# A change to a kernel

A Trainium2 kernel in raw Bass. Each change is traced through the code before it is run; then its result is given, and at the end why.

## The inputs

From the reference program:

~~~python
kernel_name = 'mk_decoder_postln_d2_seqx_r8_0e399c'
~~~

The reference program's inputs, by name, type and shape:

~~~text
x: float32 [4, 256, 128]
ctx_1024: float32 [4, 64, 128]
fside_BxSxS2_0: float32 [4, 256, 64]
mask_BxSxS2_ff0: float32 [4, 256, 64]
L0_attn_Wq: float32 [128, 128]
L0_attn_bq: float32 [128]
L0_attn_Wk: float32 [128, 128]
L0_attn_bk: float32 [128]
L0_attn_Wv: float32 [128, 128]
L0_attn_bv: float32 [128]
L0_attn_Wo: float32 [128, 128]
L0_attn_bo: float32 [128]
L0_attn_et_gate: float32 [1, 1, 1]
L0_attn_is_gate: float32 [1, 1, 1]
L0_attn_time_bias: float32 [1, 1, 500]
L0_xattn_Wq: float32 [128, 128]
L0_xattn_bq: float32 [128]
L0_xattn_Wk: float32 [128, 128]
L0_xattn_bk: float32 [128]
L0_xattn_Wv: float32 [128, 128]
L0_xattn_bv: float32 [128]
L0_xattn_Wo: float32 [128, 128]
L0_xattn_bo: float32 [128]
L0_ffn_router_w: float32 [8, 128]
L0_ffn_w1: float32 [8, 256, 128]
L0_ffn_w2: float32 [8, 128, 256]
L1_attn_Wq: float32 [128, 256]
L1_attn_Wk: float32 [128, 256]
L1_attn_Wv: float32 [128, 128]
L1_attn_Wo: float32 [128, 128]
L1_attn_lambda_q1: float32 [8]
L1_attn_lambda_k1: float32 [8]
L1_attn_lambda_q2: float32 [8]
L1_attn_lambda_k2: float32 [8]
L1_attn_gamma: float32 [128]
L1_attn_beta: float32 [128]
L1_xattn_Wq: float32 [128, 128]
L1_xattn_Wk: float32 [128, 128]
L1_xattn_Wv: float32 [128, 128]
L1_xattn_gate: float32 [1, 16, 1, 1]
L1_xattn_ln_g: float32 [128]
L1_xattn_ln_b: float32 [128]
L1_xattn_Wp: float32 [128, 128]
L1_xattn_bp: float32 [128]
L1_ffn_sg_w: float32 [256, 128]
L1_ffn_su_w: float32 [256, 128]
L1_ffn_sd_w: float32 [128, 256]
L1_ffn_router_w: float32 [8, 128]
L1_ffn_routing_bias: float32 [8]
L1_ffn_wg: float32 [8, 256, 128]
L1_ffn_wu: float32 [8, 256, 128]
L1_ffn_wd: float32 [8, 128, 256]
~~~

## The kernel

This version passes the check below. Parts that the changes do not touch are left out, as marked.

~~~python
from contextlib import ExitStack
import concourse.bass as bass
from concourse import mybir
F32 = mybir.dt.float32
BF16 = mybir.dt.bfloat16
U32 = mybir.dt.uint32
ACT = mybir.ActivationFunctionType
ALU = mybir.AluOpType
AX = mybir.AxisListType
P = 128
B, T, D = 4, 256, 128
TC = 64
H, HD = 16, 8
QT = T // P
E, HID = 8, 256
HH = HID // P
STRIP = 32
G4 = P // STRIP
NPROD = 6
KPART = (0, 0, 1, 0, 2, 1)
QPART = (0, 1, 0, 2, 0, 1)
SROWS = NPROD * HD
# ... lines 23 to 29 stand in the diff
TOP = -1.0
KINDS = ("a0", "x0", "f0", "d1", "x1", "f1")
UNITS = [(kind, b) for kind in KINDS for b in range(B)]
HEADS = {"a0": H, "x0": H, "d1": 2 * H, "x1": H}
KEYS = {"a0": T, "x0": TC, "d1": T, "x1": TC + T}
ATT = [u for u, (k, _) in enumerate(UNITS) if k[0] != "f"]
ORDER_A = {u: n for n, u in enumerate(ATT)}
# ... lines 37 to 42 left out
def b_items(kind, g):
    s0 = G4 * g
    if kind == "x0":
        return [("c", s0), ("c", s0 + 2)]
    if kind == "x1":
        return [("c", s0), ("c", s0 + 2)] + [("s", s0 + j) for j in range(G4)]
    return [("s", s0 + j) for j in range(G4)]
def groups(kind):
    return HEADS[kind] // G4
# ... lines 52 to 134 stand in the diff
    items = len(a_items(UNITS[u][0]))
    return items * n // m, items * (n + 1) // m
class Banks:
    def __init__(self, ctx, nc):
        self.full = [ctx.enter_context(nc.semaphore(f"bank{i}_full")) for i in range(8)]
        self.free = [ctx.enter_context(nc.semaphore(f"bank{i}_free")) for i in range(8)]
        self.uses = [0] * 8
        self.place = {}
        self.turn = {}
    def take(self, pe, key, pool):
        t = self.turn.get(pool, 0)
        self.turn[pool] = t + 1
        i = pool[t % len(pool)]
        n = self.uses[i]
        self.uses[i] = n + 1
        self.place[key] = (i, n)
        if n:
            pe.wait_ge(self.free[i], n)
        return i
    def await_full(self, eng, key):
        i, n = self.place[key]
        eng.wait_ge(self.full[i], n + 1)
        return i
    def await_read(self, eng, key):
        i, n = self.place[key]
        eng.wait_ge(self.free[i], n + 1)
POOL_A, POOL_B, POOL_O, POOL_M = (0, 1), (2, 3), (4, 5), (6, 7)
def decoder(nc, I, out):
    with ExitStack() as ctx:
        def sb(name, shape, dt=F32):
            return ctx.enter_context(nc.sbuf_tensor(name, shape, dt))
        def sem(name):
            return ctx.enter_context(nc.semaphore(name))
        banks = Banks(ctx, nc)
        PS = ctx.enter_context(nc.psum_tensor("PS", [P, 8, 512], F32))
# ... lines 170 to 178 left out
        W = {}
# ... lines 180 to 189 left out
        cols = {n: sb("c_" + n, [P, 1]) for n in ("a0_q", "a0_k", "x0_q", "x0_k")}
# ... lines 191 to 206 left out
        fst = PR[0:TC, 10:12, :].rearrange("p x (b t) -> p (x b) t", t=T)
        hid = [sb(f"hid{i}", [P, 3 * QT * T // 2]) for i in range(2)]
        bias_np, bias_tp = (h[:, :].bitcast(BF16).rearrange("p (c t) -> p c t", c=3) for h in hid)
        sig = sb("sig", [P, 3 * B * QT * TC // 2])
        fsp = sig[:, :].bitcast(BF16).rearrange("p (b c t) -> p b c t", b=B, c=3)
        fstp = sb("fstp", [TC, B, 3, T], BF16)
        xT = sb("xT", [P, B, T])
# ... lines 214 to 220 stand in the diff
        qp = sb("qp", [P, 3, 2 * T], BF16)
        kp = sb("kp", [P, 3, 2 * T], BF16)
        QS = sb("QS", [P, 2, 2 * H, T], BF16)
        KS = sb("KS", [P, 2, 2 * H * T], BF16)
        VX = sb("VX", [P, 2, 3, H, STRIP])
        v0 = sb("v0", [P, B, D])
        mx = sb("mx", [P, 2, 2 * H])
        mf = sb("mf", [2 * H, T])
        mr = sb("mr", [2 * H, T])
        mp = sb("mp", [2 * H, 3, T], BF16)
        OR = sb("OR", [P, 8, T])
        on = sb("on", [P, QT, D])
# ... lines 233 to 238 left out
        st = sb("st", [P, 6])
# ... lines 240 to 250 left out
        in_first = sem("in_first")
        in_a0 = sem("in_a0")
        in_cross = sem("in_cross")
        in_rest = sem("in_rest")
        late_in = sem("late_in")
        ext_done = sem("ext_done")
        win_in = sem("win_in")
        consts = sem("consts")
        zeroed = sem("zeroed")
        cleared = sem("cleared")
        ones_in = sem("ones_in")
        bias_sum = sem("bias_sum")
        setup_v = sem("setup_v")
        lam_sums = sem("lam_sums")
        act_set = sem("act_set")
# ... lines 266 to 272 stand in the diff
        qp_out = sem("qp_out")
        kp_out = sem("kp_out")
        qs_in = sem("qs_in")
        ks_in = sem("ks_in")
        mp_ready = sem("mp_ready")
        m_in = sem("m_in")
        on_ready = sem("on_ready")
        mix_out = sem("mix_out")
        mix_in = sem("mix_in")
        var_ready = sem("var_ready")
        rstd_ready = sem("rstd_ready")
        rt_in = sem("rt_in")
        rt_exp = sem("rt_exp")
        stored = sem("stored")
        ks_view = [KS[:, par, :] for par in range(2)]
        def kstack(u):
            kind, _ = UNITS[u]
            n = KEYS[kind]
            return ks_view[ORDER_A[u] % 2][:, 0:HEADS[kind] * n].rearrange("p (s t) -> p s t", t=n)
        AU = ORDER_A
# ... lines 293 to 302 left out
        def p_count(u, g):
            return pbanks_before[u] + sum(len(b_items(UNITS[u][0], x)) for x in range(g + 1))
        f_units = [u for u, (k, _) in enumerate(UNITS) if k[0] == "f"]
        e_before, n = {}, 0
        for u in f_units:
            e_before[u] = n
            n += EXPERTS[UNITS[u][0]]
        flat_e = [(u, e) for u in f_units for e in range(EXPERTS[UNITS[u][0]])]
        widths = {"a0": T, "x0": T, "d1": 2 * T, "x1": T}
        kwidths = {"a0": T, "x0": TC, "d1": 2 * T, "x1": TC + T}
        kdmas, n = {}, 0
        for u in ATT:
            n += 1
            kdmas[u] = 16 * NPROD * n
        def ks_count(u):
            return kdmas[u]
        def last_b(u):
            g = groups(UNITS[u][0]) - 1
            return ("b", u, g, len(b_items(UNITS[u][0], g)) - 1)
        def prev(u, k=1):
            return ATT[AU[u] - k] if AU[u] >= k else None
        def sent_dmas(u):
            return sum(3 * (HEADS[UNITS[v][0]] // H) for v in ATT if v <= u)
        def last_t(u):
            return ("t", u, QT - 1, groups(UNITS[u][0]) // 4 - 1)
        block = ctx.enter_context(nc.Block())
# ... lines 329 to 351 left out
        N_FIRST, N_A0, N_CROSS, N_REST = (16 * len(x) for x in (load_first, load_a0, load_cross, load_rest))
        late = [(wg[:, 0:E, :], I["wg"].rearrange("e h i -> h e i")), (wg[:, E, :], I["sg"]),
                (wu[:, 0:E, :], I["wu"].rearrange("e h i -> h e i")), (wu[:, E, :], I["su"])]
        @block.tensor
        def _(pe):
            def mm(o, l, r, start, stop):
                return pe.matmul(o, l, r, start=start, stop=stop, skip_group_check=True)
            pe.wait_ge(in_first, N_FIRST)
            pe.wait_ge(consts, 1)
            def setup_bias():
# ... lines 362 to 365 left out
                last.then_inc(banks.full[i], 1)
# ... lines 367 to 371 left out
                last.then_inc(banks.full[i], 1)
            def setup_cross():
# ... lines 374 to 377 left out
                last.then_inc(banks.full[i], 1)
                pe.wait_ge(bias_sum, 1)
                for h in range(2):
# ... lines 381 to 384 left out
                                                fs[:, 2 * h + b2, qt, :], ident[:, :])
                    last.then_inc(banks.full[i], 1)
            def tokens(u):
                kind, b = UNITS[u]
                if kind != "a0":
                    pe.wait_ge(x_new, X_COUNT[u - B])
                i = banks.take(pe, ("xt", u), POOL_M)
# ... lines 392 to 419 stand in the diff
                x = xT[:, b, :]
                if u == 0:
                    pe.wait_ge(in_a0, N_A0)
                i = banks.take(pe, ("v", u), POOL_M)
                w = W[kind + "_v"][:, :]
                if kind != "x0":
                    for qt in range(QT):
# ... lines 427 to 429 left out
                if kind == "x1":
                    mm(PS[0:TC - 1, i, 2 * D:3 * D], ctxT[:, b, 1:TC], w, True, True)
                    last = mm(PS[:, i, 3 * D:4 * D], ctx0[:, b, :], w, True, True)
                last.then_inc(banks.full[i], 1)
            def amax(u, lo, hi):
                kind, b = UNITS[u]
                items = a_items(kind)
                if kind == "a0" and b == 0:
                    pe.wait_ge(setup_v, 1)
                if lo == 0 and hi:
                    pe.wait_ge(qs_in, 16 * NPROD * (AU[u] + 1))
                    pe.wait_ge(ks_in, ks_count(u))
                q, k = QS[0:SROWS, AU[u] % 2], kstack(u)[0:SROWS]
                for it in range(lo, hi):
                    s, qt1 = items[it]
                    i = banks.take(pe, ("a", u, it), POOL_A)
                    if kind == "x1":
                        last = mm(PS[:, i, 0:TC + T - 1], q[:, s, qt1 * P:(qt1 + 1) * P], k[:, s, 1:TC + T], True, True)
                    elif kind == "x0":
                        for p in range(3):
                            r = fsp[:, b, p, :].unsqueeze(1).to_broadcast([P, G4, QT * TC])
                            mm(PS[:, i, :], identb[:, :], r, p == 0, False)
# ... lines 452 to 463 left out
                    last.then_inc(banks.full[i], 1)
            def mneg(u):
                n = HEADS[UNITS[u][0]]
                banks.await_read(pe, ("a", u, len(a_items(UNITS[u][0])) - 1))
                i = banks.take(pe, ("m", u), POOL_M)
                for qt in range(QT):
                    last = pe.transpose(PS[0:n, i, qt * P:(qt + 1) * P], mx[:, qt, 0:n], ident[:, :])
                last.then_inc(banks.full[i], 1)
            def bexp(u, g, n):
                kind, b = UNITS[u]
                if g == 0 and n == 0:
                    pe.wait_ge(m_in, 16 * MROWS * (AU[u] + 1))
# ... lines 476 to 496 left out
                last.then_inc(banks.full[i], 1)
            def pv(u, g):
                kind, b = UNITS[u]
                for n in range(len(b_items(kind, g))):
                    banks.await_read(pe, ("b", u, g, n))
# ... lines 502 to 521 left out
            def post(u, k):
# ... lines 523 to 532 left out
                last.then_inc(banks.full[i], 1)
            def ont(u):
# ... lines 535 to 537 left out
                else:
                    pe.wait_ge(on_ready, AU[u] + 1)
                src = cm if kind == "a0" else on
# ... lines 541 to 543 left out
                last.then_inc(banks.full[i], 1)
            def wo(u):
                kind, b = UNITS[u]
                banks.await_read(pe, ("ont", u))
# ... lines 548 to 550 left out
                last.then_inc(banks.full[i], 1)
            def route(u):
                kind, b = UNITS[u]
                tokens(u)
                banks.await_read(pe, ("xt", u))
                x = xT[:, b, :]
                if kind == "f0":
                    pe.wait_ge(in_rest, N_REST)
# ... lines 559 to 561 left out
                last.then_inc(banks.full[i], 1)
            def up(u, e):
                kind, b = UNITS[u]
                x = xT[:, b, :]
                if kind == "f1":
                    pe.wait_ge(late_in, 16 * len(late))
                for j, (name, w) in enumerate([("h", w1)] if kind == "f0" else [("g", wg), ("u", wu)]):
# ... lines 569 to 571 left out
                    last.then_inc(banks.full[i], 1)
            def down(u, e):
# ... lines 574 to 576 left out
                banks.await_read(pe, ("h" if kind == "f0" else "u", u, e))
# ... lines 578 to 582 left out
                                  t == 0, t == HH - 1)
                last.then_inc(banks.full[i], 1)
            for step, u, a in order():
                if step == "setup_bias":
                    setup_bias()
                elif step == "setup_cross":
# ... lines 589 to 596 stand in the diff
                    lo, hi = part_of(u, a)
                    amax(u, lo, hi)
                elif step == "mneg":
                    mneg(u)
                elif step == "bexp":
                    bexp(u, *a)
# ... lines 603 to 619 left out
        def _(act):
            act.wait_ge(in_first, N_FIRST)
            act.activation(lam[:, 4:5], gates[:, 0:1], ACT.Exp, scale=-1.0).then_inc(act_set, 1)
            def setup_rest():
                act.wait_ge(in_rest, N_REST)
# ... lines 625 to 627 left out
            def bexp(u, g, n):
                kind, b = UNITS[u]
                if n == 0 and groups_before[u] + g >= 2:
                    u2, g2 = (u, g - 2) if g >= 2 else (prev(u), groups(UNITS[prev(u)][0]) + g - 2)
                    banks.await_full(act, ("o", u2, g2))
                what, s = b_items(kind, g)[n]
                i = banks.await_full(act, ("b", u, g, n))
                pr = P if what == "s" else TC - (kind == "x1")
                act.activation(PR[0:pr, p_slot(u, g, n), :], PS[0:pr, i, :], ACT.Exp).then_inc(banks.free[i], 1)
            def pv(u, g):
                if g == 0 and prev(u) is not None:
                    banks.await_full(act, last_t(prev(u)))
                i = banks.await_full(act, ("o", u, g))
                act.copy(OR[:, g, :], PS[:, i, 0:T]).then_inc(banks.free[i], 1)
            def ont(u):
                i = banks.await_full(act, ("ont", u))
                act.copy(OT[:, :, :], PS[:, i, 0:QT * P].rearrange("p (q t) -> p q t", t=P)).then_inc(banks.free[i], 1)
            def route(u):
# ... lines 646 to 651 left out
            def ffn(u, e):
                kind, b = UNITS[u]
                ne = e_before[u] + e
                if kind == "f0":
                    i = banks.await_full(act, ("h", u, e))
                    if ne >= 2:
                        banks.await_full(act, ("y",) + flat_e[ne - 2])
                    act.activation(hs[ne % 2], PS[:, i, :], ACT.Gelu).then_inc(banks.free[i], 1)
                else:
                    i = banks.await_full(act, ("g", u, e))
# ... lines 662 to 679 stand in the diff
                    act.copy(xT[:, UNITS[u][1], :], PS[:, i, 0:T]).then_inc(banks.free[i], 1)
                if step == "route":
                    route(u)
                if step == "bexp":
                    bexp(u, *a)
                elif step == "pv":
# ... lines 686 to 691 left out
        def _(pool):
            nlink = [0]
            def link(ins):
                nlink[0] += 1
                ins.then_inc(p_chain, 1)
                pool.wait_ge(p_chain, nlink[0])
# ... lines 698 to 700 left out
            link(pool.memset(flip[:, :], 0.0))
            link(pool.affine_select(out=flip[:, :], in_=flip[:, :], compare_op=ALU.not_equal, fill=1.0,
                                    base=1 - P, pattern=[[1, P]], channel_multiplier=1))
            link(pool.tensor_copy(identb[:, :], ident[:, :]))
            link(pool.iota(iota8[:, :], pattern=[[1, E]], base=0, channel_multiplier=0,
                           allow_small_or_imprecise_dtypes=True))
# ... lines 707 to 723 stand in the diff
                pool.wait_ge(var_ready, npow[0])
# ... lines 725 to 733 stand in the diff
                    power()
        @block.sync
        def _(sp):
            for dst, src in load_first:
                sp.dma_start(dst, src).then_inc(in_first, 16)
            off = T - 1 - TB // 2
# ... lines 740 to 744 left out
            end = 2 * T - off - TB
            sp.dma_start(bass.AP(tensor=ext, offset=off + TB, ap=[[1, end], [1, 1]]),
                         bass.AP(tensor=tb, offset=TB - 1, ap=[[0, end], [1, 1]])).then_inc(ext_done, 16)
            sp.wait_ge(ext_done, 48)
            for qt in range(QT):
                sp.dma_start(win[:, qt, :], bass.AP(tensor=ext, offset=P - P * qt, ap=[[1, P], [1, T]])).then_inc(win_in, 16)
# ... lines 751 to 758 stand in the diff
                    sp.wait_ge(in_sem, 16 * NPROD * (AU[u] - 1))
                d = scr[2 * par + which]
                for (t0, tn, row, col) in tiles:
                    for p in range(3):
                        sp.dma_start(d[p, row:row + P, col:col + tn], parts_sb[:, p, t0:t0 + tn]).then_inc(out_sem, 16)
            def stack(u, par, out_sem, dst, which, in_sem, n, c0):
                d = scr[2 * par + which]
                sp.wait_ge(out_sem, 16 * sent_dmas(u))
                for j, p in enumerate((QPART, KPART)[which]):
                    src = d[p, 0:n * HD, 0:c0].rearrange("(s d) t -> d s t", d=HD)
                    sp.dma_start(dst[j * HD:(j + 1) * HD], src).then_inc(in_sem, 16)
            for step, u, a in order():
# ... lines 771 to 795 stand in the diff
                        sp.dma_start(bass.AP(tensor=mix, offset=(b * T + qt * P) * HD, ap=[[HD, P], [B * T * HD, H], [1, HD]]),
                                     on[:, qt, :].rearrange("p (h d) -> p h d", d=HD)).then_inc(mix_out, 16)
                elif step == "ont" and kind == "a0":
                    sp.wait_ge(mix_out, 16 * QT * B)
                    if u:
                        banks.await_full(sp, ("ont", u - 1))
                    sp.dma_start(cm[:, :, :], bass.AP(tensor=mix, offset=u * T * D, ap=[[D, P], [P * D, QT], [1, D]])).then_inc(mix_in, 16)
                elif step == "ffn_end" and (kind == "f1" or b == B - 1):
                    sp.wait_ge(x_new, X_COUNT[u])
                    if kind == "f1":
                        sp.dma_start(out[b].rearrange("(t p) d -> p t d", p=P), X[:, b, :, :]).then_inc(stored, 16)
                    else:
                        for dst, src in late:
                            sp.dma_start(dst, src).then_inc(late_in, 16)
            sp.wait_ge(stored, 16 * B)
        @block.vector
        def _(dve):
            nlink = [0]
            def link(ins):
                nlink[0] += 1
                ins.then_inc(v_chain, 1)
                dve.wait_ge(v_chain, nlink[0])
            def parts(src, dst, tmp_, last=None):
                link(dve.tensor_copy(dst[0], src))
                link(dve.tensor_tensor(tmp_, src, dst[0], ALU.subtract))
                link(dve.tensor_copy(dst[1], tmp_))
                ins = dve.tensor_tensor(dst[2], tmp_, dst[1], ALU.subtract)
                if last is None:
                    link(ins)
                else:
                    ins.then_inc(last, 1)
            side = [iter(())]
# ... lines 828 to 836 stand in the diff
                for key, raw, p3 in (("bn", bias_n, bias_np), ("bt", bias_t, bias_tp)):
                    i = banks.await_full(dve, key)
# ... lines 839 to 844 stand in the diff
                i = banks.await_full(dve, "ctxT")
                dve.tensor_copy(ctxT[:, :, :], PS[:, i, 0:B * TC].rearrange("p (b t) -> p b t", t=TC)).then_inc(banks.free[i], 1)
                banks.await_read(dve, "ctxT")
                link(dve.tensor_copy(ctx0[:, :, :], ctxT[:, :, 0:1].to_broadcast([P, B, P])))
                dve.tensor_tensor(fs[:, :, :, :], fs[:, :, :, :], fm[:, :, :, :], ALU.add).then_inc(bias_sum, 1)
                dve.wait_ge(bias_sum, 1)
                for h in range(2):
                    i = banks.await_full(dve, ("ft", h))
                    dve.tensor_copy(fst[:, 2 * h:2 * h + 2, :], PS[0:TC, i, :].rearrange("p (b t) -> p b t", t=T)).then_inc(banks.free[i], 1)
                banks.await_read(dve, ("ft", 1))
# ... lines 855 to 859 left out
                dve.wait_ge(setup_v, 2)
            def setup_rest():
                dve.wait_ge(in_rest, N_REST)
                link(dve.tensor_tensor(lam4[:, 0, :], lam4[:, 0, :], lam4[:, 1, :], ALU.mult))
                link(dve.tensor_tensor(lam4[:, 2, :], lam4[:, 2, :], lam4[:, 3, :], ALU.mult))
                dve.tensor_reduce(lam[:, 0:2], lam4[:, 0:4:2, :], AX.X, ALU.add).then_inc(lam_sums, 1)
# ... lines 866 to 884 stand in the diff
                i = banks.await_full(dve, ("v", u))
                if n >= 2:
                    u2 = prev(u, 2)
                    banks.await_full(dve, ("o", u2, groups(UNITS[u2][0]) - 1))
                def to_vx(rows_, kt, c):
                    o = VX[0:rows_, par, kt, :, 0:HD]
                    src = PS[0:rows_, i, c * D:(c + 1) * D].rearrange("p (h d) -> p h d", d=HD)
# ... lines 892 to 900 left out
                if kind == "x1":
                    to_vx(TC - 1, 2, 2)
                    last = dve.tensor_tensor(v0[:, b, :].rearrange("p (h d) -> p h d", d=HD),
                                             PS[:, i, 3 * D:4 * D].rearrange("p (h d) -> p h d", d=HD),
                                             gate_t[:, :].unsqueeze(2).to_broadcast([P, H, HD]), ALU.mult)
                last.then_inc(banks.free[i], 1)
            def amax(u, lo, hi):
                kind, b = UNITS[u]
                items = a_items(kind)
                if lo == 0 and hi and AU[u]:
                    banks.await_full(dve, ("m", prev(u)))
                for it in range(lo, hi):
                    s, qt = items[it]
                    i = banks.await_full(dve, ("a", u, it))
                    if kind == "x1":
                        o, src = mx[:, qt, s:s + 1], PS[:, i, 0:TC + T - 1]
                    elif kind == "x0":
                        o = mx[:, :, G4 * s:G4 * s + G4].rearrange("p q s -> p s q")
                        src = PS[:, i, :].rearrange("p (s q t) -> p s q t", q=QT, t=TC)
                    else:
                        o, src = mx[:, :, s], PS[:, i, :].rearrange("p (q t) -> p q t", t=T)
                    dve.tensor_reduce(o, src, AX.X, ALU.max).then_inc(banks.free[i], 1)
                    for _ in range(2):
                        next(side[0], None)
            def mneg(u):
                n = HEADS[UNITS[u][0]]
                i = banks.await_full(dve, ("m", u))
                if AU[u]:
                    dve.wait_ge(m_in, 16 * MROWS * AU[u])
                dve.tensor_scalar(mf[0:n, :], PS[0:n, i, 0:T], -1.0, TOP, ALU.mult, ALU.add).then_inc(banks.free[i], 1)
                banks.await_read(dve, ("m", u))
                parts(mf[0:n, :], [mp[0:n, p, :] for p in range(3)], mr[0:n, :], mp_ready)
                dve.wait_ge(mp_ready, AU[u] + 1)
# ... lines 934 to 940 left out
            def norm(src, dst, gain=None, offset=None, done=None, add=None):
# ... lines 942 to 950 left out
                for qt in range(QT):
                    ins = dve.tensor_scalar(dst[qt], src[qt], mv[:, qt, 0:1], rstd[:, qt:qt + 1], ALU.subtract, ALU.mult)
                    if gain is not None:
                        yield from hold(ins)
                        yield from hold(dve.tensor_tensor(dst[qt], dst[qt], gain, ALU.mult))
                        ins = dve.tensor_tensor(dst[qt], dst[qt], offset, ALU.add)
# ... lines 957 to 960 left out
            def post(u, k):
# ... lines 962 to 1017 left out
            def route(u):
# ... lines 1019 to 1025 left out
                else:
                    dve.tensor_tensor(lg[:, :, :], ps, rbias[:, :].unsqueeze(1).to_broadcast([P, QT, E]),
                                      ALU.add).then_inc(rt_in, 1)
                    dve.wait_ge(rt_in, nf + 1)
                    dve.sem_inc(banks.free[i], 1)
# ... lines 1031 to 1037 left out
                if kind == "f0":
                    dve.tensor_tensor(gt[:, :, 0], top[:, :, 0], top[:, :, 1], ALU.subtract).then_inc(rt_in, 1)
# ... lines 1040 to 1051 left out
            def add_expert(u, e):
                kind, b = UNITS[u]
                i = banks.await_full(dve, ("y", u, e))
                for qt in range(QT):
# ... lines 1056 to 1058 left out
                    elif e < E:
                        ins = dve.scalar_tensor_tensor(out=a_, in0=ps, scalar=gate[:, b, qt, e:e + 1], in1=a_,
                                                       op0=ALU.mult, op1=ALU.add)
                    else:
                        ins = dve.tensor_tensor(a_, ps, a_, ALU.add)
                ins.then_inc(banks.free[i], 1)
                banks.await_read(dve, ("y", u, e))
            def ffn(u, e):
                if UNITS[u][0] == "f1":
                    ne = e_before[u] + e
                    i = banks.await_full(dve, ("u", u, e))
                    banks.await_read(dve, ("g", u, e))
                    banks.await_full(dve, ("y",) + flat_e[ne - 2])
                    dve.tensor_tensor(hs[ne % 2], PS[:, i, :], sg[ne % 2], ALU.mult).then_inc(banks.free[i], 1)
                if e:
                    add_expert(u, e - 1)
            def ffn_end(u):
                kind, b = UNITS[u]
                add_expert(u, EXPERTS[kind] - 1)
                link(dve.tensor_tensor(y[:, :, :], acc[:, :, :], X[:, b, :, :], ALU.add))
                for _ in norm([y[:, qt, :] for qt in range(QT)], [X[:, b, qt, :] for qt in range(QT)], done=x_new):
                    pass
                dve.wait_ge(x_new, X_COUNT[u])
            for step, u, a in order():
# ... lines 1083 to 1089 stand in the diff
                elif step == "setup_cross":
# ... lines 1091 to 1098 stand in the diff
                    amax(u, *part_of(u, a))
                elif step == "mneg":
                    mneg(u)
                elif step == "post":
                    side[0] = post(u, a)
                elif step == "wo":
# ... lines 1105 to 1111 left out
def kernel(**inputs):
# ... lines 1113 to 1139 left out
    arrays, I = {}, {}
    for name, v in a.items():
        v = np.ascontiguousarray(v)
        arrays["in_" + name] = v
        I[name] = nc.dram_tensor("in_" + name, v.shape, mybir.dt.from_np(v.dtype), kind="ExternalInput").ap()
# ... lines 1145 to 1148 left out
~~~

## The check

Each version is built for the chip and then run in the instruction-level simulator with its race detector on. The run must end, and the outputs must be finite and agree with the reference within bounds. A version can fail by a data race, a semaphore race, a deadlock, NaN or inf, wrong values, a read of memory that it has not written, or a refusal by the build. The simulator fills memory that was never written with NaN and refuses most reads of bytes that still belong to an earlier tile.

## Change 1, to the kernel above

~~~diff
--- before.py
+++ after.py
@@ -23,7 +23,6 @@
 MROWS = 3
 SCALE = float(HD) ** -0.5
 EXPERTS = {"f0": E, "f1": E + 1}
-AFTER = 8
 LAMBDA_INIT = 0.8 - 0.6 * 2.718281828459045 ** (-0.3 * 11)
 EPS = 1e-5
 TB = 500
@@ -52,83 +51,82 @@
 def turned(u):
     return QT * groups(UNITS[u][0]) // 4
 AT_ONT, AT_WO, AT_XT, AT_PREP = 5, 6, 7, 8
-FIRST_EXPERTS, AT_EXPERTS = 20, 8
+A_FROM, A_TO = 1 / 8, 7 / 8
+def expert_steps(u):
+    return [("route", u, 0)] + [("ffn", u, e) for e in range(EXPERTS[UNITS[u][0]])] + [("ffn_end", u, 0)]
+def start(u):
+    return [("xt", u, 0), ("qprep", u, 0), ("kprep", u, 0), ("stacks", u, 0), ("vprep", u, 0)]
 def order():
-    def expert_steps(u):
-        return [("route", u, 0)] + [("ffn", u, e) for e in range(EXPERTS[UNITS[u][0]])] + [("ffn_end", u, 0)]
-    def chain(us):
-        queue = []
-        now = [0]
-        def due(until=None):
-            while queue and (queue[0][0] <= now[0] or until is not None):
-                step = queue.pop(0)[1]
-                yield step
-                if step[:2] == ("ffn_end", until):
-                    return
-        yield "xt", us[0], 0
-        yield "prep", us[0], 0
-        if UNITS[us[0]][0] == "a0":
-            yield "setup_bias", 0, 0
-        yield "amax", us[0], (0, 1)
-        yield "mneg", us[0], 0
-        yield "vprep", us[0], 0
-        yield "xt", us[1], 0
-        yield "prep", us[1], 0
-        yield "vprep", us[1], 0
-        for n, u in enumerate(us):
-            kind = UNITS[u][0]
-            G = groups(kind)
-            more, mixed = n + 1 < len(us), kind == "a0"
-            items = [(g, i) for g in range(G) for i in range(len(b_items(kind, g)))]
-            N = len(items)
-            also = {}
-            if n:
-                for k in range(turned(us[n - 1])):
-                    also.setdefault(1 + k, []).append(("post", us[n - 1], k))
-                if not mixed:
-                    also.setdefault(AT_ONT * N // 16, []).append(("ont", us[n - 1], 0))
-                    also.setdefault(AT_WO * N // 16, []).append(("wo", us[n - 1], 0))
-            if n + 2 < len(us):
-                also.setdefault(AT_XT * N // 16, []).append(("xt", us[n + 2], 0))
-                also.setdefault(AT_PREP * N // 16, []).append(("prep", us[n + 2], 0))
-            if mixed and n == 2:
-                also.setdefault(N // 2, []).append(("setup_cross", 0, 0))
-            late = N // AFTER
-            for k, (g, i) in enumerate(items):
-                yield "bexp", u, (g, i)
-                if more and k >= late:
-                    yield "amax", us[n + 1], (k - late, N - late)
-                if i == 1 and g:
-                    yield "pv", u, g - 1
-                for step in also.get(k, ()):
-                    if step[0] == "xt" and UNITS[step[1]][0] == "d1":
-                        yield from due(step[1] - B)
-                    yield step
-                    if step[0] == "wo" and UNITS[step[1]][0] in ("x0", "x1"):
-                        steps = expert_steps(step[1] + B)
-                        queue += [(n + 1 if j < FIRST_EXPERTS else n + 1 + AT_EXPERTS / 16, st)
-                                  for j, st in enumerate(steps)]
-                now[0] = n + (k + 1) / (N + 1)
-                yield from due()
-            if more:
+    first = [u for u in ATT if UNITS[u][0] == "a0"]
+    rest = [u for u in ATT if UNITS[u][0] != "a0"]
+    yield from start(0)[:4]
+    yield "setup_bias", 0, 0
+    yield from start(1)[:4]
+    yield "amax", 0, (0, 1)
+    yield "mneg", 0, 0
+    yield "vprep", 0, 0
+    yield "vprep", 1, 0
+    yield from chain(first)
+    v0, v1 = rest[:2]
+    yield "kprep", v1, 0
+    for k in range(turned(first[-1])):
+        yield "post", first[-1], k
+    for n, u in enumerate(first):
+        yield "ont", u, 0
+        yield "wo", u, 0
+        if n < 2:
+            yield "xt", rest[n], 0
+            yield "qprep", rest[n], 0
+            yield "stacks", rest[n], 0
+    yield "vprep", v0, 0
+    yield "vprep", v1, 0
+    yield "amax", v0, (0, 1)
+    yield "mneg", v0, 0
+    yield from chain(rest)
+    for k in range(turned(rest[-1])):
+        yield "post", rest[-1], k
+    yield "ont", rest[-1], 0
+    yield "wo", rest[-1], 0
+    for step in expert_steps(rest[-1] + B):
+        yield step
+def chain(us):
+    for n, u in enumerate(us):
+        kind = UNITS[u][0]
+        G = groups(kind)
+        more, mixed = n + 1 < len(us), kind == "a0"
+        items = [(g, i) for g in range(G) for i in range(len(b_items(kind, g)))]
+        N = len(items)
+        also = {}
+        if n:
+            for k in range(turned(us[n - 1])):
+                also.setdefault(1 + k, []).append(("post", us[n - 1], k))
+            if not mixed:
+                also.setdefault(AT_ONT * N // 16, []).append(("ont", us[n - 1], 0))
+                also.setdefault(AT_WO * N // 16, []).append(("wo", us[n - 1], 0))
+        if n + 2 < len(us):
+            for step, at in (("xt", AT_XT), ("qprep", AT_PREP), ("kprep", AT_PREP)):
+                also.setdefault(at * N // 16, []).append((step, us[n + 2], 0))
+        if mixed and n == 2:
+            also.setdefault(N // 2, []).append(("setup_cross", 0, 0))
+        if mixed and n == 3:
+            also.setdefault(N // 2, []).append(("kprep", B, 0))
+        lo, hi = int(N * A_FROM), int(N * A_TO)
+        for k, (g, i) in enumerate(items):
+            yield "bexp", u, (g, i)
+            if more and lo <= k < hi:
+                yield "amax", us[n + 1], (k - lo, hi - lo)
+            if i == 1 and g:
+                yield "pv", u, g - 1
+            yield from also.get(k, ())
+            if more and k == min(hi, N - 1):
                 yield "mneg", us[n + 1], 0
-            now[0] = n + 1
-            yield from due()
-            yield "pv", u, G - 1
-            if n + 2 < len(us):
-                yield "vprep", us[n + 2], 0
-        for k in range(turned(us[-1])):
-            yield "post", us[-1], k
-            now[0] += 1 / 16
-            yield from due()
-        for u in us if UNITS[us[0]][0] == "a0" else us[-1:]:
-            yield "ont", u, 0
-            yield "wo", u, 0
-        if UNITS[us[-1]][0] == "x1":
-            yield from due(us[-1] + B - 1)
-            yield from expert_steps(us[-1] + B)
-    for kinds in (("a0",), ("x0", "d1", "x1")):
-        yield from chain([u for u, (k, _) in enumerate(UNITS) if k in kinds])
+        yield "pv", u, G - 1
+        if n + 2 < len(us):
+            yield "stacks", us[n + 2], 0
+        if n and UNITS[us[n - 1]][0] in ("x0", "x1"):
+            yield from expert_steps(us[n - 1] + B)
+        if n + 2 < len(us):
+            yield "vprep", us[n + 2], 0
 X_COUNT = {u: n + 1 for n, u in enumerate(u for step, u, _ in order() if step in ("wo", "ffn_end"))}
 def part_of(u, part):
     n, m = part
@@ -214,7 +212,6 @@
         ctx0 = sb("ctx0", [P, B, P])
         qf = sb("qf", [P, 2 * T])
         kf = sb("kf", [P, 2 * T])
-        rf = sb("rf", [P, 2 * T])
         vf = sb("vf", [P, 2 * T])
         hs = [h[:, 0:HH * T] for h in hid]
         sg = [sig[:, 0:HH * T], vf[:, :]]
@@ -266,7 +263,6 @@
         v_chain = sem("v_chain")
         p_chain = sem("p_chain")
         x_new = sem("x_new")
-        q_ready = sem("q_ready")
         k_ready = sem("k_ready")
         qp_ready = sem("qp_ready")
         kp_ready = sem("kp_ready")
@@ -392,28 +388,30 @@
                 for qt in range(QT):
                     last = pe.transpose(PS[:, i, qt * P:(qt + 1) * P], X[:, b, qt, :], ident[:, :])
                 last.then_inc(banks.full[i], 1)
-            def prep(u):
+            def qprep(u):
+                kind, b = UNITS[u]
+                if kind == "d1" and b == 0:
+                    pe.wait_ge(in_rest, N_REST)
+                banks.await_read(pe, ("xt", u))
+                i = banks.take(pe, ("q", u), POOL_M)
+                for c in range(HEADS[kind] // H):
+                    last = mm(PS[:, i, c * T:(c + 1) * T], W[kind + "_q"][:, c * D:(c + 1) * D], xT[:, b, :], True, True)
+                last.then_inc(banks.full[i], 1)
+            def kprep(u):
                 kind, b = UNITS[u]
                 if kind == "x0" and b == 0:
                     pe.wait_ge(setup_v, 2)
-                elif kind == "d1" and b == 0:
-                    pe.wait_ge(in_rest, N_REST)
-                x = xT[:, b, :]
-                banks.await_read(pe, ("xt", u))
-                nq = HEADS[kind] // H
-                i = banks.take(pe, ("q", u), POOL_M)
-                for c in range(nq):
-                    last = mm(PS[:, i, c * T:(c + 1) * T], W[kind + "_q"][:, c * D:(c + 1) * D], x, True, True)
-                last.then_inc(banks.full[i], 1)
+                if kind != "x0":
+                    banks.await_read(pe, ("xt", u))
                 i = banks.take(pe, ("k", u), POOL_M)
                 at = 0
                 if kind in ("x0", "x1"):
                     last = mm(PS[:, i, 0:TC], W[kind + "_k"][:, :], ctxT[:, b, :], True, True)
                     at = TC
                 if kind != "x0":
-                    for c in range(nq):
-                        last = mm(PS[:, i, at + c * T:at + (c + 1) * T], W[kind + "_k"][:, c * D:(c + 1) * D], x,
-                                  True, True)
+                    for c in range(HEADS[kind] // H):
+                        last = mm(PS[:, i, at + c * T:at + (c + 1) * T], W[kind + "_k"][:, c * D:(c + 1) * D],
+                                  xT[:, b, :], True, True)
                 last.then_inc(banks.full[i], 1)
             def vprep(u):
                 kind, b = UNITS[u]
@@ -589,8 +587,10 @@
                     setup_cross()
                 elif step == "route":
                     route(u)
-                elif step == "prep":
-                    prep(u)
+                elif step == "qprep":
+                    qprep(u)
+                elif step == "kprep":
+                    kprep(u)
                 elif step == "vprep":
                     vprep(u)
                 elif step == "amax":
@@ -662,18 +662,8 @@
                     if UNITS[flat_e[ne - 2][0]][0] == "f1":
                         banks.await_read(act, ("u",) + flat_e[ne - 2])
                     act.activation(sg[ne % 2], PS[:, i, :], ACT.Silu).then_inc(banks.free[i], 1)
-            def mneg(u):
-                n = HEADS[UNITS[u][0]]
-                act.wait_ge(mp_ready, AU[u] + 1)
-                if AU[u] < 2:
-                    act.wait_ge(zeroed, 1)
-                    act.wait_ge(cleared, 3)
-                for p in range(MROWS):
-                    act.dma_start(QS[SROWS + p:SROWS + p + 1, AU[u] % 2, 0:n, :], mp[0:n, p, :]).then_inc(m_in, 16)
             for step, u, a in order():
-                if step == "mneg":
-                    mneg(u)
-                if step == "prep" and UNITS[u] == ("d1", 0):
+                if step == "qprep" and UNITS[u] == ("d1", 0):
                     setup_rest()
                 if step in ("xt", "route"):
                     i = banks.await_full(act, ("xt", u))
@@ -707,17 +697,21 @@
             link(pool.memset(ones3[:, :], 1.0))
             pool.memset(neghalf[:, :], -0.5).then_inc(consts, 1)
             pool.memset(QS[:, 0, :, :].bitcast(F32), 0.0).then_inc(zeroed, 1)
-            def parts(u, src, dst, w, ready, done, sent):
+            def kprep(u):
                 n = AU[u]
-                pool.wait_ge(ready, n + 1)
+                pool.wait_ge(k_ready, n + 1)
                 if n:
-                    pool.wait_ge(sent, 16 * sent_dmas(prev(u)))
-                x = src[:, 0:w]
-                link(pool.tensor_copy(dst[:, 0, 0:w], x))
-                link(pool.tensor_tensor(rf[:, 0:w], x, dst[:, 0, 0:w], ALU.subtract))
-                link(pool.tensor_copy(dst[:, 1, 0:w], rf[:, 0:w]))
-                pool.tensor_tensor(dst[:, 2, 0:w], rf[:, 0:w], dst[:, 1, 0:w], ALU.subtract).then_inc(done, 1)
-                pool.wait_ge(done, n + 1)
+                    pool.wait_ge(kp_out, 16 * sent_dmas(prev(u)))
+                w = kwidths[UNITS[u][0]]
+                x, part = kf[:, 0:w], [kp[:, p, 0:w] for p in range(3)]
+                link(pool.tensor_copy(part[0], x))
+                link(pool.tensor_tensor(x, x, part[0], ALU.subtract))
+                link(pool.tensor_copy(part[1], x))
+                pool.tensor_tensor(part[2], x, part[1], ALU.subtract).then_inc(kp_ready, 1)
+                pool.wait_ge(kp_ready, n + 1)
+                if n == 0:
+                    pool.memset(QS[:, 1, :, :].bitcast(F32), 0.0).then_inc(zeroed, 1)
+                    pool.memset(KS[:, 1, :].bitcast(F32), 0.0).then_inc(zeroed, 1)
             npow = [0]
             def power():
                 npow[0] += 1
@@ -725,9 +719,8 @@
                 pool.tensor_tensor(rstd[:, :], ve[:, :], neghalf[:, :], ALU.pow).then_inc(rstd_ready, 1)
             for step, u, a in order():
                 kind, b = UNITS[u]
-                if step == "prep":
-                    parts(u, qf, qp, widths[kind], q_ready, qp_ready, qp_out)
-                    parts(u, kf, kp, kwidths[kind], k_ready, kp_ready, kp_out)
+                if step == "kprep":
+                    kprep(u)
                 elif step == "post" and kind == "x1" and a == turned(u) - 1 or step == "wo" and kind == "d1":
                     power()
                 if step in ("wo", "ffn_end"):
@@ -751,8 +744,6 @@
             for group, done in ((load_a0, in_a0), (load_cross, in_cross)):
                 for dst, src in group:
                     sp.dma_start(dst, src).then_inc(done, 16)
-            sp.wait_ge(zeroed, 1)
-            sp.wait_ge(cleared, 1)
             def send(u, par, parts_sb, ready, out_sem, which, in_sem, tiles):
                 sp.wait_ge(ready, AU[u] + 1)
                 if AU[u] >= 2:
@@ -771,25 +762,37 @@
                 kind, b = UNITS[u]
                 if step == "vprep" and u == 0:
                     for par in range(2):
-                        sp.wait_ge(zeroed, 1)
-                        sp.wait_ge(cleared, 3)
+                        sp.wait_ge(zeroed, 3)
+                        sp.wait_ge(cleared, 1)
                         sp.dma_start(KS[SROWS:SROWS + MROWS, par, :].rearrange("p (n w) -> p n w", w=512),
                                      ones3[:, :].unsqueeze(1).to_broadcast([MROWS, 2 * H * T // 512, 512])).then_inc(ones_in, 16)
                     for dst, src in load_rest:
                         sp.dma_start(dst, src).then_inc(in_rest, 16)
-                if step == "prep":
-                    par, n = AU[u] % 2, HEADS[kind]
-                    tiles = [(c * T, T, c * P, 0) for c in range(n // H)]
-                    send(u, par, qp, qp_ready, qp_out, 0, qs_in, tiles)
+                par = AU.get(u, 0) % 2
+                if step == "qprep":
+                    send(u, par, qp, qp_ready, qp_out, 0, qs_in, [(c * T, T, c * P, 0) for c in range(HEADS[kind] // H)])
+                elif step == "kprep":
                     if kind == "x0":
                         tiles = [(0, TC, 0, 0)]
                     elif kind == "x1":
                         tiles = [(0, TC + T, 0, 0)]
+                    else:
+                        tiles = [(c * T, T, c * P, 0) for c in range(HEADS[kind] // H)]
                     send(u, par, kp, kp_ready, kp_out, 1, ks_in, tiles)
+                elif step == "stacks":
+                    n = HEADS[kind]
                     if AU[u] >= 2:
                         banks.await_full(sp, last_b(prev(u, 2)))
+                    else:
+                        sp.wait_ge(zeroed, 1 + 2 * AU[u])
+                        sp.wait_ge(cleared, 1)
                     stack(u, par, qp_out, QS[:, par, 0:n, :], 0, qs_in, n, T)
                     stack(u, par, kp_out, kstack(u), 1, ks_in, n, KEYS[kind])
+                elif step == "mneg":
+                    n = HEADS[kind]
+                    sp.wait_ge(mp_ready, AU[u] + 1)
+                    for p in range(MROWS):
+                        sp.dma_start(QS[SROWS + p:SROWS + p + 1, par, 0:n, :], mp[0:n, p, :]).then_inc(m_in, 16)
                 elif step == "post" and kind == "a0" and a == turned(u) - 1:
                     sp.wait_ge(on_ready, AU[u] + 1)
                     for qt in range(QT):
@@ -828,9 +831,6 @@
             dve.memset(KS[:, 0, :].bitcast(F32), 0.0).then_inc(cleared, 1)
             dve.wait_ge(in_first, N_FIRST)
             def setup_bias():
-                dve.memset(KS[:, 1, :].bitcast(F32), 0.0).then_inc(cleared, 1)
-                dve.memset(QS[:, 1, :, :].bitcast(F32), 0.0).then_inc(cleared, 1)
-                link(dve.memset(VX[:, :, :, :, :], 1.0))
                 dve.wait_ge(act_set, 1)
                 link(dve.tensor_scalar(lam[:, 6:7], lam[:, 4:5], 1.0, None, ALU.add))
                 link(dve.reciprocal(lam[:, 6:7], lam[:, 6:7]))
@@ -839,6 +839,7 @@
                     dve.tensor_scalar(raw[:, :], PS[:, i, :], lam[:, 6:7], gates[:, 1:2], ALU.mult, ALU.add).then_inc(banks.free[i], 1)
                     banks.await_read(dve, key)
                     parts(raw[:, :], [p3[:, p, :] for p in range(3)], vf[:, :], setup_v if key == "bt" else None)
+                link(dve.memset(VX[:, :, :, :, :], 1.0))
                 dve.wait_ge(setup_v, 1)
             def setup_cross():
                 dve.wait_ge(in_cross, N_CROSS)
@@ -866,19 +867,27 @@
                 dve.wait_ge(act_set, 3)
                 link(dve.tensor_scalar(lam[:, 5:6], lam[:, 3:4], -LAMBDA_INIT, None, ALU.add))
                 link(dve.tensor_tensor(lam[:, 5:6], lam[:, 5:6], lam[:, 2:3], ALU.subtract))
-            def prep(u):
-                kind, b = UNITS[u]
-                par, n = AU[u] % 2, AU[u]
-                for which, dst, w, ready, taken in (("q", qf, widths[kind], q_ready, qp_ready),
-                                                    ("k", kf, kwidths[kind], k_ready, kp_ready)):
-                    i = banks.await_full(dve, (which, u))
-                    if n:
-                        dve.wait_ge(taken, n)
-                    bias = cols[kind + "_" + which][:, 0:1] if kind in ("a0", "x0") else 0.0
-                    dve.tensor_scalar(dst[:, 0:w], PS[:, i, 0:w], bias, SCALE if which == "q" else 1.0,
-                                      ALU.add, ALU.mult).then_inc(ready, 1)
-                    dve.wait_ge(ready, n + 1)
-                    dve.sem_inc(banks.free[i], 1)
+            def qprep(u):
+                kind, b = UNITS[u]
+                w = widths[kind]
+                i = banks.await_full(dve, ("q", u))
+                bias = cols[kind + "_q"][:, 0:1] if kind in ("a0", "x0") else 0.0
+                dve.tensor_scalar(qf[:, 0:w], PS[:, i, 0:w], bias, SCALE, ALU.add, ALU.mult).then_inc(banks.free[i], 1)
+                banks.await_read(dve, ("q", u))
+                if AU[u]:
+                    dve.wait_ge(qp_out, 16 * sent_dmas(prev(u)))
+                parts(qf[:, 0:w], [qp[:, p, 0:w] for p in range(3)], qf[:, 0:w], qp_ready)
+                dve.wait_ge(qp_ready, AU[u] + 1)
+            def kprep(u):
+                kind, b = UNITS[u]
+                n, w = AU[u], kwidths[kind]
+                i = banks.await_full(dve, ("k", u))
+                if n:
+                    dve.wait_ge(kp_ready, n)
+                bias = cols[kind + "_k"][:, 0:1] if kind in ("a0", "x0") else 0.0
+                dve.tensor_scalar(kf[:, 0:w], PS[:, i, 0:w], bias, None, ALU.add).then_inc(banks.free[i], 1)
+                banks.await_read(dve, ("k", u))
+                dve.sem_inc(k_ready, 1)
             def vprep(u):
                 kind, b = UNITS[u]
                 par, n = AU[u] % 2, AU[u]
@@ -1083,7 +1092,7 @@
                 if step not in ("amax", "bexp", "pv", "ffn"):
                     for _ in side[0]:
                         pass
-                if step == "prep" and UNITS[u] == ("d1", 0):
+                if step == "qprep" and UNITS[u] == ("d1", 0):
                     setup_rest()
                 if step == "setup_bias":
                     setup_bias()
@@ -1091,8 +1100,10 @@
                     setup_cross()
                 elif step == "route":
                     route(u)
-                elif step == "prep":
-                    prep(u)
+                elif step == "qprep":
+                    qprep(u)
+                elif step == "kprep":
+                    kprep(u)
                 elif step == "vprep":
                     vprep(u)
                 elif step == "amax":
~~~

### Trace

1. The hunks, in order.
   - Constants: `AFTER` goes. `A_FROM, A_TO`, `start`, and a new `order()` and `chain()` come. `prep` becomes `qprep`, `kprep`, `stacks`.
   - Buffers and semaphores: `rf` and `q_ready` go.
   - PE: `qprep` and `kprep` take POOL_M banks; the `in_rest` and `setup_v` waits move.
   - ACT: its `mneg` DMAs are removed; `setup_rest` is keyed on `qprep`.
   - Pool: `kprep` splits kf in place into kp, and clears QS[1] and KS[1] at n == 0, raising `zeroed` to 3.
   - SP: two early waits are removed, the ones wait becomes zeroed 3 / cleared 1, send and stack become separate steps, and `mneg` DMAs go here.
   - DVE: clears of parity 1 removed, the VX memset moved, `qprep` splits q itself, `kprep` signals `k_ready`.

2. Opening order. `start(0)[:4]` gives xt, qprep, kprep, stacks of unit 0. Then come setup_bias, `start(1)[:4]`, `amax 0`, `mneg 0`, vprep 0, vprep 1. Every engine walks this list. Before, `amax 0` and `mneg 0` stood ahead of `prep` of unit 1.

3. Do the clears cover parity 1? Pool's kprep(0) waits for its own kp_ready 1, then raises `zeroed` to 2 and 3. `stacks` of unit 1 does `sp.wait_ge(zeroed, 1 + 2 * AU[u])`, that is 3, and `cleared` 1 covers KS[0]. The ones DMA waits for 3 as well, and mneg's row DMAs follow these waits on SP. `cleared` still has its one increment, on KS[:, 0]. Closed.

4. Is the in-place split sound? DVE calls `parts(qf, ..., qf)`: copy to part 0, subtract in place, copy, subtract, each joined by `link`. The first writer of qf for unit u follows the previous unit's `dve.wait_ge(qp_ready, ...)`. DVE writes kf only after `kp_ready` reaches n, and `sem_inc(k_ready)` follows `await_read`, so the PSUM read and kf write have completed. The operands are SBUF for Pool. Closed.

5. Can qp or kp be overwritten during a send? For unit 1 DVE waits qp_out ≥ 16·3 = 48 and Pool waits kp_out ≥ 48. Each a0 unit sends 3 DMAs. Unit 1's sends need qp_ready 2 / kp_ready 2, which exist only after those waits, so no unit-1 increment can help meet 48. For kprep(5), issued before stacks(4), Pool waits for kp_out 16·15 = 240 first, so SP's later wait for 240 is also exact. Closed.

6. The same question for qs_in. `stack` issues NPROD = 6 DMAs of 16, so unit 0 contributes 96 and unit 1 another 96. PE's amax(0) does `pe.wait_ge(qs_in, 16 * NPROD * (AU[u] + 1))`, which is 96. Can unit 1's six DMAs be in flight then? What SP meets before them:
   - `send` for unit 1: qp_ready 2 and kp_ready 2; the `in_sem` wait is only under `if AU[u] >= 2`.
   - `stacks`: zeroed 3, cleared 1.
   - `stack`: qp_out ≥ 96, kp_out ≥ 96.

   None names qs_in or ks_in.

7. Does another engine supply the order? PE issues qprep(1) and kprep(1) before amax(0), so the matmuls for unit 1 do not stand behind the wait for 96. Pool's kprep(1) waits k_ready 2 and kp_out 48. DVE's qprep(1) waits its bank and qp_out 48. setup_bias in between concerns bias banks and `setup_v`. In the old order PE's prep(1) followed amax(0), and all unit-1 data hung on that wait; that link is gone.

8. Does the SP queue order it? The Trainium skill's DMA page says a DMA is spread over up to 16 engines that finish independently, that completion is not FIFO per issuing engine, and that two DMAs in flight sharing one semaphore can let a wait pass on the later one's increments. But SP has no wait on qs_in between the two stacks, so for the race detector the wait for 96 can likely be met with part of it from unit 1's transfers. ks_in has the same form: `ks_count(0)` = 96, with stack(1) adding to it. The shared count is the fault.

9. A middle trip of the chain. In `chain(first)`, stacks(2) waits last_b(0). amax(1) starts at k = int(N/8), before unit 0's last bexp, and PE has then waited qs_in 192. Thus stack(2) cannot meet the 192 wait. stacks(3) waits last_b(1), issued behind amax(2)'s wait for 288. The steady chain is exact.

10. The seam between chains. rest[0] = 4 and rest[1] = 5. The order is qprep(4), stacks(4), ont/wo 1, qprep(5), stacks(5), and only later `amax 4`. amax(4) waits qs_in ≥ 16·6·5 = 480. stacks(5) waits last_b(3), already issued, and send(5) waits only 16·6·4 = 384. So again SP has no wait on qs_in that covers stack(4) before it issues stack(5), and PE's wait is for 480. This is the fault of step 8 again.

11. mneg on SP: it waits mp_ready AU+1. DVE waits m_in 48·AU before rewriting mf and the parts, and the next row DMAs need the next mp_ready. PE's `m_in` wait is exact. For unit 0 SP reaches mneg after stacks(1), whose prerequisites do not include mp_ready, so there is no cycle.

12. VX memset now follows the last parts op of setup_bias, which raises setup_v without a link. They touch different buffers (VX against bias_tp), `link` orders the memset, and vprep 0 comes later. Space falls with rf gone.

13. Weighing. No wait cycle, illegal operand or unwritten read was found in the printed lines. The first fault met is the shared count on qs_in and ks_in at amax(0): a wait for 96 while twelve DMAs worth 192 can be issued. It follows from the dependence structure and does not need an unlucky timing for a race detector to see it. So a semaphore race is the forecast.

Verdict before the run: it fails with a semaphore race (chance of passing: 14 in 100).

### Result

The version failed with a semaphore race.

~~~text
SemaphoreRace: SP (I-6681) increments semaphore 139:qs_in from 96 to 112 and is not ordered after PE (I-81)'s wait for it >= 96, which can be met by SP (I-6657) (incremented it to 16), SP (I-6658) (incremented it to 32), SP (I-6659) (incremented it to 48), SP (I-6660) (incremented it to 64), SP (I-6661) (incremented it to 80), SP (I-6662) (incremented it to 96) and also by SP (I-6658) (incremented it to 32), SP (I-6659) (incremented it to 48), SP (I-6660) (incremented it to 64), SP (I-6661) (incremented it to 80), SP (I-6662) (incremented it to 96) and this update: on hardware the wait may pass after either.
~~~

## Trying a fix

Steps 6 to 8 and 10 found this fault. The update from 96 to 112 is the first transfer of `stack` for unit 1; PE's wait for 96 is `amax(0)`'s. A repair can order each unit's increments after the previous unit's. A wait inside `stack` serves both `qs_in` and `ks_in`, at the opening, the seam and `send`'s reuse wait.

~~~diff
--- before.py
+++ after.py
@@ -756,4 +756,6 @@
                 d = scr[2 * par + which]
                 sp.wait_ge(out_sem, 16 * sent_dmas(u))
+                if AU[u]:
+                    sp.wait_ge(in_sem, 16 * NPROD * AU[u])
                 for j, p in enumerate((QPART, KPART)[which]):
                     src = d[p, 0:n * HD, 0:c0].rearrange("(s d) t -> d s t", d=HD)
~~~

Unit n's six increments now follow a wait for all 96·n earlier ones, so no PE or `send` wait can count a later transfer in place of an earlier one. The new wait names only DMAs that SP has already issued, so it adds no cycle, and it needs no new semaphore or space. The remaining risk is a second fault hidden by the first, in the split `zeroed` counts, the reordered experts or left-out lines. Chance of passing: 77 in 100.

The patched version passed the check.

The run confirms that the message is gone and shows no second fault; the patched version was not run on a chip. The patch cures the fault but adds more order than needed. `QS` and `KS` have two halves, yet each `stack` after the first now waits for the previous unit's rows. In the steady chain step 9 had already found that order. One semaphore per half, at `sem("qs_in")` and `sem("ks_in")`, with the waits counted per half, would need no added wait inside `stack`.

## Why change 1 failed

The rule comes from the message and the Trainium skill's DMA page: two batches in flight on one semaphore can fill a wait early. Where DMA increments of 16 share one count, as here, an increment that the wait did not count is safe only if it is ordered after the wait or after the increments that the wait counted. Before the change, PE issued `prep` of unit 1 after `amax` of unit 0, which gave the first order.

The trace in hindsight. The forecast was right. Steps 6 to 8 decided it, and they hold: six DMAs worth 96 per unit, and no wait on `qs_in` between the two stacks. Recounted: 48 for three sends, 240 for fifteen, 480 for five stacks, 384 for the send of unit 5. The result settles the doubt on `qs_in`; `ks_in` in step 8 and the seam in step 10 have the same form but are not named by the message. The patched version orders all of them, since the wait stands inside `stack` and serves every unit after the first. No deciding step rested on left-out lines.

To carry over. When a reordering issues the DMAs of a second double-buffered slot before the consumer's wait for the first, check whether both slots count on one semaphore, and whether some wait still separates the second batch from the first count.
